# A change to a kernel

A Trainium2 kernel in raw Bass. Each change is traced through the code before it is run; then its result is given, and at the end why.

## The inputs

From the reference program:

~~~python
kernel_name = 'mk_early_fusion_d1_tok_img1024_r4_10bf60'
~~~

The reference program's inputs, by name, type and shape:

~~~text
x: float32 [32, 256, 64, 2]
txt: float32 [32, 77, 256]
L0_tok_log_dt: float32 [256]
L0_tok_inv_A_real: float32 [256, 64]
L0_tok_A_imag: float32 [256, 64]
L0_tok_B_ri: float32 [256, 64, 2]
L0_attn_w_attn: float32 [256, 768]
L0_attn_b_attn: float32 [768]
L0_attn_w_proj: float32 [256, 256]
L0_attn_b_proj: float32 [256]
L0_ffn_ln_g: float32 [256]
L0_ffn_ln_b: float32 [256]
L0_ffn_bn_g: float32 [256]
L0_ffn_bn_b: float32 [256]
L0_ffn_bn_mean: float32 [256]
L0_ffn_bn_var: float32 [256]
L0_ffn_Wr: float32 [256, 8]
L0_ffn_br: float32 [8]
L0_ffn_W_down: float32 [8, 256, 64]
L0_ffn_b_down: float32 [8, 64]
L0_ffn_W_up: float32 [8, 64, 256]
L0_ffn_b_up: float32 [8, 256]
~~~

## The kernel

This version passes the check below. Parts that the changes do not touch are left out, as marked.

~~~python
import concourse.bass as bass
from concourse import mybir
from collections import namedtuple
from contextlib import ExitStack
F32 = mybir.dt.float32
F16 = mybir.dt.float16
BF16 = mybir.dt.bfloat16
U32 = mybir.dt.uint32
ALU = mybir.AluOpType
ACT = mybir.ActivationFunctionType
AX = mybir.AxisListType
P = 128
BATCH, HK, NS, D = 32, 256, 64, 256
TXT = 77
SEQ = HK + TXT
SEQP = 3 * P
HEADS, DH = 16, 16
# ... lines 18 to 23 stand in the diff
HPC = 16
CHUNKS = HP // HPC
LV = 128
SQUARINGS = 7
QT = [(0, TXT), (TXT, TXT + P), (TXT + P, SEQ)]
KT = [(0, 0), (P, P), (2 * P, 2 * P)]
W0, W1, W2 = SEQ, SEQ - P, SEQ - 2 * P
def build_tokens(nc, x, log_dt, inv_a, a_imag, b_ri, scratch):
    x_v = x.rearrange("c (h q) n r -> c h (q n r)", q=2)
    scr_v = scratch.rearrange("c (h q) l -> q c h l", q=2)
    ctx = ExitStack()
    with ctx:
        def sb(name, shape, dt=F32):
            return ctx.enter_context(nc.sbuf_tensor(name, shape, dt))
        def sem(name):
            return ctx.enter_context(nc.semaphore(name))
# ... lines 40 to 64 left out
        tp = ctx.enter_context(nc.psum_tensor("tp", [P, 2, 512], F32))
        kp = [[ctx.enter_context(nc.psum_tensor(f"kp{q}{s}", [P, 4, LV], F32)) for s in range(2)] for q in range(2)]
# ... lines 67 to 89 left out
        LINKS = 1 + 4 * SQUARINGS
# ... lines 91 to 102 left out
        with nc.Block() as block:
            @block.sync
            def _(sp):
# ... lines 106 to 130 left out
            def _(pool):
# ... lines 132 to 134 left out
                pool.affine_select(out=ident[:], in_=ident[:], compare_op=ALU.not_equal, fill=1.0, base=0,
                                   pattern=[[-1, P]], channel_multiplier=1).then_inc(ident_set, 1)
# ... lines 137 to 160 left out
            def _(act):
# ... lines 162 to 172 left out
                def body(k, m, q):
# ... lines 174 to 177 left out
                    for g in range(4):
                        act.wait_ge(k_ready, 4 * k + g + 1)
                        for par in range(2):
                            rows = slice(64 * par, 64 * par + 64)
# ... lines 182 to 184 left out
            def _(dve):
                n = [0]
                def step(ins):
# ... lines 188 to 234 left out
                def body(k, m, q):
                    hs = bass.ds(HPC * k, HPC)
                    base = LINKS * k
# ... lines 238 to 243 left out
                    for s in range(SQUARINGS):
# ... lines 245 to 256 left out
                        ins = dve.tensor_tensor(hi, hi, tmp, ALU.add)
# ... lines 258 to 267 left out
            def _(pe):
                pe.wait_ge(ident_set, 2)
                pe.wait_ge(pre_ready, 4)
                for j in range(4):
                    ins = pe.transpose(tp[:, 0, P * j:P * j + P], pre[:, j].rearrange("p q n -> p (q n)"), ident[:])
# ... lines 273 to 275 left out
                def turn_c(k, m, q):
# ... lines 277 to 279 left out
                    for ri in range(2):
                        for t in range(4):
                            src = xin[q][:, t, :].rearrange("p (f r) -> p r f", r=2)[:, ri, :]
                            ins = pe.transpose(tp[:, ri, P * t:P * t + P], src, ident[:])
                    ins.then_inc(ct_ready, 1)
                turn_c(0, 0, 0)
                def body(k, m, q):
# ... lines 287 to 290 left out
                    for g in range(4):
                        if not (isinstance(k, int) and k == 0 and g < 2):
                            pe.wait_ge(k_taken, 8 * k + 2 * g - 2)
                        pe.sem_inc(pe_passed, 1)
                        for h in range(4 * g, 4 * g + 4):
                            for par in range(2):
                                rows = slice(64 * par, 64 * par + 64)
                                for ri in range(2):
                                    ins = pe.matmul(kp[par][g % 2][rows, h % 4, :],
                                                    a[q][rows, ri, h, :, :].rearrange("p i c -> p (i c)"),
                                                    v[q][rows, ri, h, :], start=ri == 0, stop=ri == 1)
# ... lines 302 to 317 stand in the diff
def batch(m, e):
    return Batch(2 * m + e, m + e // 2, e % 2)
def live(b):
    return not isinstance(b.at, int) or 0 <= b.at < BATCH
# ... lines 322 to 329 left out
def need(eng, sem, count):
    if not isinstance(count, int) or count > 0:
# ... lines 332 to 343 stand in the diff
            k += len(SLICES)
# ... lines 345 to 353 stand in the diff
    with ctx:
        def sb(name, shape, dt=F32):
            return ctx.enter_context(nc.sbuf_tensor(name, shape, dt))
        def sem(name):
            return ctx.enter_context(nc.semaphore(name))
# ... lines 359 to 371 stand in the diff
        lng = sb("lng", [P, CD])
        lnb = sb("lnb", [P, CD])
        bng = sb("bng", [P, CD])
        bnb = sb("bnb", [P, CD])
        bnm = sb("bnm", [P, CD])
        bnv = sb("bnv", [P, CD])
        bns = sb("bns", [P, CD])
        bnt = sb("bnt", [P, CD])
        h = sb("h", [P, 3, D])
        stats = sb("stats", [P, 3, 6])
        mv = sb("mv", [P, 3, 2])
# ... lines 383 to 398 stand in the diff
        h2 = sb("h2", [P, 3, D])
        stats2 = sb("stats2", [P, 3, 6])
# ... lines 401 to 403 left out
        zn = sb("zn", [P, 3, D])
        zt = sb("zt", [P, CD, SEQ])
        zsum = sb("zsum", [P, CD])
        zb = sb("zb", [P, CD])
# ... lines 408 to 414 left out
        wd = sb("wd", [P, CD, HID])
        wu = sb("wu", [HID + 1, D])
        bd = sb("bd", [HID, 1])
        hid = sb("hid", [HID + 1, SEQ])
# ... lines 419 to 432 stand in the diff
        var_ready = sem("var_ready")
        rstd_ready = sem("rstd_ready")
# ... lines 435 to 448 stand in the diff
        stats2_ready = sem("stats2_ready")
        mv2_ready = sem("mv2_ready")
# ... lines 451 to 458 left out
        esum_ready = sem("esum_ready")
        gate_ready = sem("gate_ready")
# ... lines 461 to 467 stand in the diff
                col = "(c p) -> p c"
# ... lines 469 to 475 stand in the diff
                sp.dma_start(brt[:], b_r.unsqueeze(0).broadcast_to([P, EXPERTS])).then_inc(weights_in, 16)
                for dst, src in ((lng, ln_g), (lnb, ln_b), (bng, bn_g), (bnb, bn_b), (bnm, bn_mean), (bnv, bn_var)):
                    sp.dma_start(dst[:], src.rearrange(col, p=P), allow_slow_non_contiguous=True).then_inc(weights_in, 16)
                sp.wait_ge(pool_set, NEED_POOL)
                sp.wait_ge(dve_set, 1)
# ... lines 481 to 483 left out
                def body(m, e):
# ... lines 485 to 489 left out
                        sp.sem_inc(passed["sp"], 1)
                        load(h, b, h_in)
                    b = batch(m, e - 1)
                    if live(b):
                        need(sp, taken["pr2"], b.at)
                        sp.sem_inc(passed["sp"], 1)
                        load(res, b, res_in)
                    b = batch(m, e - 2)
                    if live(b):
                        sp.wait_ge(topi_ready, b.at + 1)
                        sp.sem_inc(passed["sp"], 1)
                        x = sp.value_load(topi[0:1, 0:1], min_val=0, max_val=EXPERTS - 1)
                        one = bass.ds(x, 1)
                        sp.dma_start(wd[:], w_down[one, :, :].rearrange("e (c p) f -> p (e c) f", p=P)).then_inc(expert_in, 16)
# ... lines 504 to 509 stand in the diff
                        sp.dma_start(o[:, 0:HK, :].rearrange("b (t p) l -> p (b t) l", p=P), ob[:, 0:2, :]).then_inc(stored, 16)
                        sp.dma_start(o[:, HK:SEQ, :].rearrange("b p l -> p b l"), ob[0:TXT, 2:3, :]).then_inc(stored, 16)
                iterations(sp, body)
                sp.wait_ge(stored, 32 * BATCH)
            @block.gpsimd
            def _(pool):
# ... lines 516 to 541 stand in the diff
                    pool.sem_inc(passed["pool"], 1)
                    pool.tensor_scalar(var[:], src[:, :, 1], scale, eps, ALU.mult, ALU.add).then_inc(mid, 1)
                    pool.wait_ge(mid, b.at + 1)
                    pool.sem_inc(passed["pool"], 1)
                    pool.tensor_tensor(rstd[:], var[:], minus_half[:, 0:3], ALU.pow).then_inc(ready, 1)
                def body(m, e):
                    now = batch(m, e)
                    for j in range(JOBS):
                        if live(now):
                            p = pr[j % PSLOTS]
# ... lines 552 to 554 left out
                            for ap, pat in ((p[:, 0:2, 0:P], two),
                                            (p[:, 2, :].rearrange("p (a c) -> p a c", c=W1)[:, :, 0:P], two),
                                            (p[:, 0:2, W0:W0 + W2], [[0, 2], [1, W2]])):
                                pool.affine_select(out=ap, in_=ap, compare_op=ALU.is_ge, fill=0.0, base=0,
                                                   pattern=pat, channel_multiplier=-1).then_inc(causal, 1)
                        b = batch(m, e - 1)
                        if j == 3 and live(b):
                            pool.wait_ge(res_in, 32 * b.at + 32)
                            pool.sem_inc(passed["pool"], 1)
                            pool.tensor_tensor(res[:], res[:], bp[:].unsqueeze(1).broadcast_to([P, 3, D]), ALU.add).then_inc(res_ready, 1)
                        if j == 5 and live(batch(m, e + 2)):
                            power(mv, 1.0, EPS, var1, rstd1, batch(m, e + 2), mv_ready, var_ready, rstd_ready)
                        if j == 6 and live(b):
                            power(mv2, 1.0 + EPS, EPS * EPS, var2, rstd2, b, mv2_ready, var2_ready, rstd2_ready)
                power(mv, 1.0, EPS, var1, rstd1, batch(0, 0), mv_ready, var_ready, rstd_ready)
                iterations(pool, body)
            @block.scalar
            def _(act):
# ... lines 573 to 629 stand in the diff
                dve.memset(h[:, 2, :], 0.0)
                dve.memset(res[:, 2, :], 0.0)
                dve.memset(h2[:, 2, :], 0.0)
                dve.memset(on[:, 2, :], 0.0).then_inc(setup_done, 1)
                dve.wait_ge(setup_done, 1)
# ... lines 635 to 650 stand in the diff
                    dve.wait_ge(ready, 3 * b.at + 3)
                    dve.sem_inc(passed["dve"], 1)
                    for t in range(3):
                        dve.bn_aggr(mean_var[:, t, :], stat[:, t, :]).then_inc(done, 1)
                def normalise(dst, src, mean_var, rstd, b, got, done):
                    dve.wait_ge(got, b.at + 1)
                    dve.sem_inc(passed["dve"], 1)
                    for t in range(3):
                        dve.tensor_scalar(dst[:, t, :], src[:, t, :], mean_var[:, t, 0:1], rstd[:, t:t + 1],
                                          ALU.subtract, ALU.mult).then_inc(done, 1)
                def first_norm_stats(b):
# ... lines 662 to 676 stand in the diff
                        dve.tensor_tensor(v[b.par][:, 0:2, :, 0:DH], db[:].rearrange("p (t h d) -> p t h d", t=2, d=DH),
                                          bv[:].unsqueeze(1).broadcast_to([P, 2, HEADS, DH]), ALU.add).then_inc(taken[name], 1)
                    elif name == "v2":
                        dve.wait_ge(made[name], b.at + 1)
                        dve.tensor_tensor(v[b.par][0:TXT, 2, :, 0:DH], db[0:TXT, 0:D].rearrange("p (h d) -> p h d", d=DH),
                                          bv[0:TXT], ALU.add).then_inc(taken[name], 1)
                    elif name in ("ot0", "ot1", "ot2"):
                        t = int(name[2])
# ... lines 685 to 694 stand in the diff
                        dve.tensor_tensor(h2[:, 0:2, :], db[:].rearrange("p (t n) -> p t n", t=2), res[:, 0:2, :],
                                          ALU.add).then_inc(taken[name], 1)
                    elif name == "pr2":
                        dve.wait_ge(made[name], b.at + 1)
                        dve.tensor_tensor(h2[0:TXT, 2, :], db[0:TXT, 0:D], res[0:TXT, 2, :], ALU.add).then_inc(taken[name], 1)
                        dve.wait_ge(taken["pr01"], b.at + 1)
                        dve.wait_ge(taken["pr2"], b.at + 1)
                        statistics(h2, stats2, mv2, b, stats2_ready, mv2_ready)
                    elif name == "rt":
                        dve.wait_ge(made[name], b.at + 1)
# ... lines 705 to 711 left out
                        dve.tensor_scalar(shifted[:], logit[:], top[:, 0:1], None, ALU.subtract).then_inc(shifted_ready, 1)
                    elif name == "fu01":
                        dve.wait_ge(made[name], b.at + 1)
                        need(dve, stored, 32 * b.at)
                        dve.scalar_tensor_tensor(ob[:, 0:2, :], db[:].rearrange("p (t n) -> p t n", t=2), gate[:], h2[:, 0:2, :],
                                                 ALU.mult, ALU.add).then_inc(taken[name], 1)
                    elif name == "fu2":
                        dve.wait_ge(made[name], b.at + 1)
# ... lines 720 to 756 stand in the diff
                            dve.reciprocal(gate[:], esum[:]).then_inc(gate_ready, 1)
                        if j == 2 and live(b):
                            dve.wait_ge(gate_ready, b.at + 1)
                            dve.sem_inc(passed["dve"], 1)
                        b = batch(m, e + 2)
                        if j == 4 and live(b):
                            first_norm_stats(b)
                        if j == 6 and live(b):
# ... lines 765 to 768 left out
                        if j == 7 and live(b):
# ... lines 770 to 772 left out
                            dve.tensor_tensor(zb[:], zb[:], bnt[:], ALU.add).then_inc(zb_ready, 1)
                first_norm_stats(batch(0, 0))
                normalise(xn, h, mv, rstd1, batch(0, 0), rstd_ready, xn_ready)
                iterations(dve, body)
            @block.tensor
            def _(pe):
                pe.wait_ge(pool_set, NEED_POOL)
                pe.wait_ge(dve_set, 1)
# ... lines 781 to 786 stand in the diff
                        c = int(name[2])
                        pe.wait_ge(xn_ready, 3 * b.at + 3)
                        for t in range(3):
# ... lines 790 to 803 stand in the diff
                        for t, (q0, q1) in enumerate(QT):
                            n = q1 - q0
# ... lines 806 to 812 stand in the diff
                        c = int(name[2])
                        for t in range(3):
                            k = tile(t)
# ... lines 816 to 821 stand in the diff
                                ins = pe.matmul(db[0:k.stop - k.start, D * n:D * n + D], ont[:, c, k], wp[:, c, :],
                                                start=c == 0, stop=c == CD - 1)
                    elif name in ("zt0", "zt1"):
                        c = int(name[2])
                        pe.wait_ge(zn_ready, 3 * b.at + 3)
                        for t in range(3):
                            k = tile(t)
                            n = k.stop - k.start
                            ins = pe.transpose(db[:, k], zn[0:n, t, P * c:P * c + P], ident[0:n, 0:n])
                    elif name == "rt":
                        pe.wait_ge(zb_ready, b.at + 1)
                        for c in range(CD):
                            ins = pe.matmul(db[:, 0:EXPERTS], zb[:, c:c + 1].broadcast_to([P, P]), wrt[:, c, :],
# ... lines 835 to 903 stand in the diff
        'L0_ffn_bn_b', 'L0_ffn_bn_mean', 'L0_ffn_bn_var', 'L0_ffn_Wr', 'L0_ffn_br', 'L0_ffn_W_down',
# ... lines 905 to 923 left out
~~~

## The check

Each version is built for the chip and then run in the instruction-level simulator with its race detector on. The run must end, and the outputs must be finite and agree with the reference within bounds. A version can fail by a data race, a semaphore race, a deadlock, NaN or inf, wrong values, a read of memory that it has not written, or a refusal by the build. The simulator fills memory that was never written with NaN and refuses most reads of bytes that still belong to an earlier tile.

## Change 1, to the kernel above

~~~diff
--- before.py
+++ after.py
@@ -18,6 +18,7 @@
 EXPERTS, HID = 8, 64
 EPS = 1e-5
 CD = D // P
+HR = 4 * DH
 MASKED = -30000.0
 EULER = 2.718281828459045
 HP = HK // 2
@@ -302,16 +303,18 @@
                         ins.then_inc(k_ready, 1)
                 chunks(pe, body)
 STEPS = [
-    [("xt0", 1), ("xt1", 1), ("rt", -2)],
-    [("q0", 1), ("k0", 1), ("q1", 1)],
-    [("k1", 1), ("fd", -2), ("v01", 1)],
-    [("fu01", -2), ("nm1", 0), ("fu2", -2)],
-    [("v2", 1), ("ot0", -1), ("ot1", -1)],
-    [("ot2", -1), ("ox0", -1), ("ox1", -1)],
-    [("pr01", -1), ("pr2", -1)],
-    [("nm0", 1), ("zt0", -1), ("zt1", -1)],
+    ["st0", ("xt0", 1, 0), "st1", ("xt1", 1, 1), "sc", ("rt", -2, 0), ("pv3", -1, 1)],
+    ["st0", ("q0", 1, 0), "st1", ("k0", 1, 1), "sc", ("q1", 1, 0)],
+    ["st0", ("k1", 1, 1), "st1", ("fd", -2, 0), "sc", ("pv0", 0, 1)],
+    ["st0", ("nm1", 0, 1), "st1", ("fu01", -2, 0), "sc", ("fu2", -2, 1)],
+    ["st0", ("ot0", -1, 0), "st1", ("ot1", -1, 1), "sc", ("ot2", -1, 0), ("pv1", 0, 1)],
+    ["st0", ("ox0", -1, 0), "st1", ("ox1", -1, 1), "sc", ("pr01", -1, 0), ("pr2", -1, 1)],
+    ["st0", "st1", ("v01", 1, 0), "sc", ("pv2", 0, 1)],
+    ["st0", ("nm0", 1, 0), "st1", ("v2", 1, 1), "sc", ("zt0", -1, 0), ("zt1", -1, 1)],
 ]
-SLICES = [s for step in STEPS for s in step]
+SLICES = [x for step in STEPS for x in step if not isinstance(x, str)]
+ACT_TAKES = ("xt0", "xt1", "q0", "q1", "k0", "k1", "nm0", "nm1", "ox0", "ox1", "zt0", "zt1", "rt", "fd",
+             "pv0", "pv1", "pv2", "pv3")
 JOBS = 8
 PSLOTS = 4
 Batch = namedtuple("Batch", "at half par")
@@ -332,12 +335,9 @@
         eng.wait_ge(sem, count)
 def score_job(m, e, j):
     return (batch(m, e + 1), j - 3) if j >= 3 else (batch(m, e), j + 5)
-def pv_group(m, e, j):
-    if j % 2:
-        return None
-    b, g = (batch(m, e - 1), 3) if j == 0 else (batch(m, e), j // 2 - 1)
-    return (b, g) if live(b) else None
-def slice_before(m, e, k):
+def slice_before(m, e, name):
+    k = [x[0] for x in SLICES].index(name)
+    bank = SLICES[k][2]
     while True:
         k -= 1
         if k < 0:
@@ -345,9 +345,9 @@
             e -= 1
         if e < -1 and isinstance(m, int):
             return None
-        name, d = SLICES[k]
-        if live(batch(m, e + d)):
-            return name, batch(m, e + d)
+        other, d, its = SLICES[k]
+        if its == bank and live(batch(m, e + d)):
+            return other, batch(m, e + d)
 def build_layer(nc, scratch, txt, w_attn, b_attn, w_proj, b_proj, ln_g, ln_b, bn_g, bn_b, bn_mean, bn_var,
                 w_r, b_r, w_down, b_down, w_up, b_up, out):
     ctx = ExitStack()
@@ -359,13 +359,15 @@
         ident = sb("ident", [P, P])
         ident16 = sb("ident16", [P, P], BF16)
         later = sb("later", [P, P], BF16)
-        pick = sb("pick", [P, 8, P], BF16)
         minus_half = sb("minus_half", [P, 4])
-        halves = sb("halves", [P, 8])
+        band = sb("band", [P, 8])
+        band2 = sb("band2", [P, 4])
         wa = sb("wa", [P, CD, 3 * D])
         wp = sb("wp", [P, CD, D])
         wrt = sb("wrt", [P, CD, EXPERTS])
-        bqk = sb("bqk", [P, 4])
+        bqk = sb("bqk", [HR, 8])
+        wah = sb("wah", [P, CD, 3 * D], F16)
+        wal = sb("wal", [P, CD, 3 * D], F16)
         bv = sb("bv", [P, HEADS, DH])
         bp = sb("bp", [P, D])
         brt = sb("brt", [P, EXPERTS])
@@ -383,16 +385,19 @@
         var1 = sb("var1", [P, 3])
         rstd1 = sb("rstd1", [P, 3])
         xn = sb("xn", [P, 3, D])
-        xnt = sb("xnt", [P, CD, SEQ])
-        qs = [sb(f"qs{q}", [P, CD, 2, SEQ], F16) for q in range(2)]
-        ks = sb("ks", [P, CD, 2, SEQ], F16)
-        km = [sb(f"km{q}", [P, HEADS, 2, SEQP], F16) for q in range(2)]
+        xh = sb("xh", [P, CD, SEQ], F16)
+        xl = sb("xl", [P, CD, SEQ], F16)
+        qa = [sb(f"qa{q}", [P, 4, SEQ], F16) for q in range(2)]
+        qb = [sb(f"qb{q}", [P, 4, SEQ], F16) for q in range(2)]
+        kh = sb("kh", [P, 4, SEQ], F16)
+        kl = sb("kl", [HR, 4, SEQ], F16)
+        ka = [sb(f"ka{q}", [P, HEADS, SEQP], F16) for q in range(2)]
+        kb = [sb(f"kb{q}", [P, HEADS, SEQP], F16) for q in range(2)]
         v = [sb(f"v{q}", [P, 3, HEADS, 2 * DH]) for q in range(2)]
         mx = [sb(f"mx{u}", [P, 3, P]) for u in range(2)]
-        nmt = [sb(f"nmt{u}", [P, SEQ], BF16) for u in range(2)]
         pr = [sb(f"pr{s}", [P, 3, W0 + W2]) for s in range(PSLOTS)]
         ot = [sb(f"ot{q}", [P, 4, SEQ]) for q in range(2)]
-        rden = sb("rden", [P, HEADS])
+        rden = sb("rden", [P, 3, HEADS])
         on = sb("on", [P, 3, D])
         ont = sb("ont", [P, CD, SEQ])
         res = sb("res", [P, 3, D])
@@ -419,14 +424,14 @@
         ob = sb("ob", [P, 3, D])
         st = ctx.enter_context(nc.psum_tensor("st", [P, 3, 512], F32))
         sc = ctx.enter_context(nc.psum_tensor("sc", [P, 3, 512], F32))
-        otp = ctx.enter_context(nc.psum_tensor("otp", [P, 512], F32))
-        db = ctx.enter_context(nc.psum_tensor("db", [P, 512], F32))
+        banks = [ctx.enter_context(nc.psum_tensor(f"shared{q}", [P, 512], F32)) for q in range(2)]
+        bank_of = {n: banks[q] for n, _, q in SLICES}
         weights_in = sem("weights_in")
         pool_set = sem("pool_set")
         dve_set = sem("dve_set")
         setup_done = sem("setup_done")
-        made = {n: sem(f"made_{n}") for n, _ in SLICES}
-        taken = {n: sem(f"taken_{n}") for n, _ in SLICES}
+        made = {n: sem(f"made_{n}") for n, _, _ in SLICES}
+        taken = {n: sem(f"taken_{n}") for n, _, _ in SLICES}
         h_in = sem("h_in")
         stats_ready = sem("stats_ready")
         mv_ready = sem("mv_ready")
@@ -435,14 +440,16 @@
         xn_ready = sem("xn_ready")
         qh_ready = sem("qh_ready")
         kh_ready = sem("kh_ready")
+        xh_ready = sem("xh_ready")
+        nm_half = sem("nm_half")
+        kh_twice = [sem(f"kh_twice{c}") for c in range(2)]
+        qh_twice = sem("qh_twice")
         km_ready = sem("km_ready")
         sc_ready = sem("sc_ready")
         mx_ready = sem("mx_ready")
         st_ready = sem("st_ready")
         exp_done = sem("exp_done")
         causal = sem("causal")
-        pv_done = sem("pv_done")
-        ot_taken = sem("ot_taken")
         rden_ready = sem("rden_ready")
         res_in = sem("res_in")
         res_ready = sem("res_ready")
@@ -461,7 +468,7 @@
         expert_in = sem("expert_in")
         stored = sem("stored")
         passed = {n: sem(f"passed_{n}") for n in ("sp", "pool", "dve", "pe")}
-        NEED_POOL = 14
+        NEED_POOL = 15
         with nc.Block() as block:
             @block.sync
             def _(sp):
@@ -469,7 +476,7 @@
                 sp.dma_start(wa[:], w_attn.rearrange("(c p) n -> p c n", p=P)).then_inc(weights_in, 16)
                 sp.dma_start(wp[:], w_proj.rearrange("(c p) n -> p c n", p=P)).then_inc(weights_in, 16)
                 sp.dma_start(wrt[:], w_r.rearrange("(c p) n -> p c n", p=P)).then_inc(weights_in, 16)
-                sp.dma_start(bqk[:], b_attn[0:2 * D].rearrange(col, p=P), allow_slow_non_contiguous=True).then_inc(weights_in, 16)
+                sp.dma_start(bqk[:], b_attn[0:2 * D].rearrange("(c r) -> r c", r=HR), allow_slow_non_contiguous=True).then_inc(weights_in, 16)
                 sp.dma_start(bv[:].rearrange("p h d -> p (h d)"),
                              b_attn[2 * D:3 * D].unsqueeze(0).broadcast_to([P, D])).then_inc(weights_in, 16)
                 sp.dma_start(bp[:], b_proj.unsqueeze(0).broadcast_to([P, D])).then_inc(weights_in, 16)
@@ -504,6 +511,17 @@
                         sp.dma_start(bd[:], b_down[one, :].rearrange("e f -> f e"), allow_slow_non_contiguous=True).then_inc(expert_in, 16)
                         sp.dma_start(wu[0:HID, :], w_up[one, :, :].rearrange("e f d -> (e f) d")).then_inc(expert_in, 16)
                         sp.dma_start(wu[HID:HID + 1, :], b_up[one, :]).then_inc(expert_in, 16)
+                    nxt = batch(m, e + 1)
+                    if live(nxt):
+                        for c in range(2):
+                            sp.wait_ge(kh_ready, 4 * nxt.at + 2 * c + 2)
+                            sp.sem_inc(passed["sp"], 1)
+                            sp.dma_start(kh[HR:P, 2 * c:2 * c + 2, :], kh[0:HR, 2 * c:2 * c + 2, :]).then_inc(kh_twice[c], 16)
+                            if c == 0:
+                                sp.wait_ge(qh_ready, 4 * nxt.at + 4)
+                                sp.sem_inc(passed["sp"], 1)
+                                sp.dma_start(qb[nxt.par][0:HR], qa[nxt.par][0:HR]).then_inc(qh_twice, 16)
+                    if live(b):
                         sp.wait_ge(taken["fu2"], b.at + 1)
                         sp.sem_inc(passed["sp"], 1)
                         o = out[bass.ds(b.at, 1), :, :]
@@ -516,26 +534,32 @@
                 pool.memset(ident[:], 0.0).then_inc(pool_set, 1)
                 pool.memset(ident16[:], 0.0).then_inc(pool_set, 1)
                 pool.memset(later[:], 0.0).then_inc(pool_set, 1)
-                pool.memset(pick[:], 1.0).then_inc(pool_set, 1)
                 pool.memset(minus_half[:], -0.5).then_inc(pool_set, 1)
-                pool.memset(halves[:], 1.0).then_inc(pool_set, 1)
+                pool.memset(band[:], 1.0).then_inc(pool_set, 1)
+                pool.wait_ge(pool_set, 5)
+                pool.memset(kb[0][HR:P], 1.0).then_inc(pool_set, 1)
                 pool.wait_ge(pool_set, 6)
                 for t in (ident, ident16):
                     pool.affine_select(out=t[:], in_=t[:], compare_op=ALU.not_equal, fill=1.0, base=0,
                                        pattern=[[-1, P]], channel_multiplier=1).then_inc(pool_set, 1)
                 pool.affine_select(out=later[:], in_=later[:], compare_op=ALU.is_ge, fill=MASKED, base=0,
                                    pattern=[[-1, P]], channel_multiplier=1).then_inc(pool_set, 1)
-                pool.affine_select(out=pick[:], in_=pick[:], compare_op=ALU.is_equal, fill=0.0, base=0,
-                                   pattern=[[-1, 8], [0, P]], channel_multiplier=1).then_inc(pool_set, 1)
-                pool.affine_select(out=halves[:], in_=halves[:], compare_op=ALU.is_ge, fill=0.0, base=0,
+                for q in range(2):
+                    pool.wait_ge(pool_set, 9 + q)
+                    rows = kb[1 - q][HR:P].rearrange("p (c r) k -> p c r k", r=4)
+                    src = kb[0][HR:P].rearrange("p (c r) k -> p c r k", r=4)
+                    pool.affine_select(out=rows, in_=src, compare_op=ALU.is_equal, fill=0.0, base=0,
+                                       pattern=[[0, 4], [-1, 4], [0, SEQP]], channel_multiplier=1).then_inc(pool_set, 1)
+                pool.wait_ge(pool_set, 11)
+                pool.affine_select(out=band[:], in_=band[:], compare_op=ALU.is_ge, fill=0.0, base=0,
                                    pattern=[[-DH, 8]], channel_multiplier=1).then_inc(pool_set, 1)
-                pool.wait_ge(pool_set, 11)
-                pool.affine_select(out=halves[:], in_=halves[:], compare_op=ALU.is_ge, fill=0.0, base=DH - 1,
+                pool.wait_ge(pool_set, 12)
+                pool.affine_select(out=band[:], in_=band[:], compare_op=ALU.is_ge, fill=0.0, base=DH - 1,
                                    pattern=[[DH, 8]], channel_multiplier=-1).then_inc(pool_set, 1)
                 pool.wait_ge(dve_set, 1)
                 pool.wait_ge(weights_in, 13 * 16)
                 pool.tensor_scalar(bns[:], bnv[:], 1.0, EPS, ALU.mult, ALU.add).then_inc(pool_set, 1)
-                pool.wait_ge(pool_set, 13)
+                pool.wait_ge(pool_set, 14)
                 pool.tensor_tensor(bns[:], bns[:], minus_half[:, 0:CD], ALU.pow).then_inc(pool_set, 1)
                 def power(src, scale, eps, var, rstd, b, got, mid, ready):
                     pool.wait_ge(got, 3 * b.at + 3)
@@ -573,57 +597,57 @@
                 act.wait_ge(dve_set, 1)
                 act.wait_ge(pool_set, NEED_POOL)
                 def take(name, b):
+                    db = bank_of[name]
+                    act.wait_ge(made[name], b.at + 1)
                     if name in ("xt0", "xt1"):
-                        act.wait_ge(made[name], b.at + 1)
-                        act.copy(xnt[:, int(name[2]), :], db[:, 0:SEQ]).then_inc(taken[name], 1)
+                        act.copy(xh[:, int(name[2]), :], db[:, 0:SEQ]).then_inc(xh_ready, 1)
                     elif name in ("q0", "q1"):
-                        c = int(name[1])
-                        act.wait_ge(made[name], b.at + 1)
-                        act.activation(qs[b.par][:, c, 0, :], db[:, 0:SEQ], ACT.Identity, bias=bqk[:, c:c + 1]).then_inc(qh_ready, 1)
+                        for c in (2 * int(name[1]), 2 * int(name[1]) + 1):
+                            act.activation(qa[b.par][0:HR, c, :], db[HR * (c % 2):HR * (c % 2) + HR, 0:SEQ], ACT.Identity,
+                                           bias=bqk[:, c:c + 1]).then_inc(qh_ready, 1)
                     elif name in ("k0", "k1"):
-                        c = int(name[1])
-                        act.wait_ge(made[name], b.at + 1)
-                        need(act, km_ready, HEADS * b.at)
-                        act.activation(ks[:, c, 0, :], db[:, 0:SEQ], ACT.Identity, bias=bqk[:, 2 + c:3 + c]).then_inc(kh_ready, 1)
+                        need(act, km_ready, 2 * HEADS * b.at)
+                        for c in (2 * int(name[1]), 2 * int(name[1]) + 1):
+                            act.activation(kh[0:HR, c, :], db[HR * (c % 2):HR * (c % 2) + HR, 0:SEQ], ACT.Identity,
+                                           bias=bqk[:, 4 + c:5 + c]).then_inc(kh_ready, 1)
                     elif name in ("nm0", "nm1"):
-                        act.wait_ge(made[name], b.at + 1)
-                        act.mul(nmt[int(name[2])][:], db[:, 0:SEQ], -1.0).then_inc(taken[name], 1)
+                        c = 2 * int(name[2])
+                        act.mul(qb[b.par][HR:HR + 32, c, :], db[HR:HR + 32, 0:SEQ], -1.0).then_inc(nm_half, 1)
+                        act.mul(qb[b.par][HR:HR + 32, c + 1, :], db[HR + 32:P, 0:SEQ], -1.0).then_inc(taken[name], 1)
                     elif name in ("ox0", "ox1"):
-                        act.wait_ge(made[name], b.at + 1)
                         act.copy(ont[:, int(name[2]), :], db[:, 0:SEQ]).then_inc(taken[name], 1)
                     elif name in ("zt0", "zt1"):
                         c = int(name[2])
-                        act.wait_ge(made[name], b.at + 1)
                         act.activation(zt[:, c, :], db[:, 0:SEQ], ACT.Identity, bias=lnb[:, c:c + 1], scale=lng[:, c:c + 1],
                                        accum_out=zsum[:, c:c + 1]).then_inc(taken[name], 1)
                     elif name == "rt":
                         act.wait_ge(shifted_ready, b.at + 1)
                         act.activation(expd[:], shifted[:], ACT.Exp, accum_out=esum[:]).then_inc(esum_ready, 1)
                     elif name == "fd":
-                        act.wait_ge(made[name], b.at + 1)
                         act.activation(hid[0:HID, :], db[0:HID, 0:SEQ], ACT.Relu, bias=bd[:]).then_inc(taken[name], 1)
+                    elif name[0:2] == "pv":
+                        act.copy(ot[b.par][:, int(name[2]), :], db[:, 0:SEQ]).then_inc(taken[name], 1)
+                def exps(b, j):
+                    p = pr[j % PSLOTS]
+                    act.wait_ge(st_ready, JOBS * b.at + j + 1)
+                    need(act, made[f"pv{(j - 4) % JOBS // 2}"], b.at + (1 if j >= 4 else 0))
+                    act.activation(p[:, 0:2, :], st[:, 0:2, 0:W0 + W2], ACT.Exp).then_inc(exp_done, 1)
+                    act.activation(p[:, 2, :], st[:, 2, 0:2 * W1], ACT.Exp).then_inc(exp_done, 1)
                 def body(m, e):
-                    now = batch(m, e)
                     for j in range(JOBS):
-                        slices = [(n, batch(m, e + d)) for n, d in STEPS[j] if live(batch(m, e + d))]
-                        if live(now):
-                            p = pr[j % PSLOTS]
-                            act.wait_ge(st_ready, JOBS * now.at + j + 1)
-                            need(act, pv_done, 4 * now.at + j // 2 - 1)
-                            act.activation(p[:, 0:2, :], st[:, 0:2, 0:W0 + W2], ACT.Exp).then_inc(exp_done, 1)
-                            act.activation(p[:, 2, :], st[:, 2, 0:2 * W1], ACT.Exp).then_inc(exp_done, 1)
-                        for n, b in slices:
-                            take(n, b)
-                        g = pv_group(m, e, j)
-                        if g is not None:
-                            b, g = g
-                            act.wait_ge(pv_done, 4 * b.at + g + 1)
-                            act.copy(ot[b.par][:, g, :], otp[:, 0:SEQ]).then_inc(ot_taken, 1)
+                        for item in STEPS[j]:
+                            if item == "st1" and live(batch(m, e)):
+                                exps(batch(m, e), j)
+                            elif not isinstance(item, str) and live(batch(m, e + item[1])):
+                                if item[0] in ACT_TAKES:
+                                    take(item[0], batch(m, e + item[1]))
                 iterations(act, body)
             @block.vector
             def _(dve):
                 for q in range(2):
-                    dve.memset(km[q][:], 0.0)
+                    dve.memset(ka[q][:], 0.0)
+                    dve.memset(kb[q][0:HR], 0.0)
+                    dve.memset(qb[q][:], 0.0)
                     dve.memset(v[q][:], 0.0)
                     dve.memset(mx[q][:], 0.0)
                 dve.memset(hid[HID:HID + 1, :], 1.0)
@@ -635,16 +659,21 @@
                 for q in range(2):
                     dve.memset(v[q][:, :, :, DH:DH + 1], 1.0)
                 dve.wait_ge(weights_in, 13 * 16)
-                dve.tensor_scalar(bqk[:, 0:2], bqk[:, 0:2], 0.25, None, ALU.mult)
-                dve.tensor_scalar(wa[:, :, 0:D], wa[:, :, 0:D], 0.25, None, ALU.mult).then_inc(dve_set, 1)
+                dve.tensor_scalar(bqk[:, 0:4], bqk[:, 0:4], 0.25, None, ALU.mult)
+                dve.tensor_scalar(wa[:, :, 0:D], wa[:, :, 0:D], 0.25, None, ALU.mult).then_inc(setup_done, 1)
+                dve.wait_ge(setup_done, 2)
+                dve.tensor_copy(wah[:], wa[:]).then_inc(setup_done, 1)
+                dve.wait_ge(setup_done, 3)
+                dve.tensor_tensor(wal[:], wa[:], wah[:], ALU.subtract).then_inc(dve_set, 1)
                 dve.wait_ge(pool_set, NEED_POOL)
+                dve.tensor_tensor(band2[:], band[:, 0:4], band[:, 4:8], ALU.add)
                 dve.tensor_tensor(bns[:], bns[:], bng[:], ALU.mult).then_inc(setup_done, 1)
-                dve.wait_ge(setup_done, 2)
+                dve.wait_ge(setup_done, 4)
                 dve.tensor_tensor(bnt[:], bns[:], bnm[:], ALU.mult).then_inc(setup_done, 1)
-                dve.wait_ge(setup_done, 3)
+                dve.wait_ge(setup_done, 5)
                 dve.tensor_tensor(bnt[:], bnb[:], bnt[:], ALU.subtract)
                 dve.tensor_scalar(bns[:], bns[:], 1.0 / SEQ, None, ALU.mult).then_inc(setup_done, 1)
-                dve.wait_ge(setup_done, 4)
+                dve.wait_ge(setup_done, 6)
                 def statistics(src, stat, mean_var, b, ready, done):
                     for t in range(3):
                         dve.bn_stats(stat[:, t, :], src[:, t, :]).then_inc(ready, 1)
@@ -662,15 +691,24 @@
                     dve.wait_ge(h_in, 32 * b.at + 32)
                     statistics(h, stats, mv, b, stats_ready, mv_ready)
                 def take(name, b):
-                    if name in ("q0", "q1"):
-                        c = int(name[1])
-                        dve.wait_ge(qh_ready, 2 * b.at + c + 1)
-                        dve.scalar_tensor_tensor(qs[b.par][:, c, 1, :], db[:, 0:SEQ], bqk[:, c:c + 1], qs[b.par][:, c, 0, :],
-                                                 ALU.add, ALU.subtract).then_inc(taken[name], 1)
+                    db = bank_of[name]
+                    if name in ("xt0", "xt1"):
+                        c = int(name[2])
+                        dve.wait_ge(xh_ready, 2 * b.at + c + 1)
+                        dve.tensor_tensor(xl[:, c, :], db[:, 0:SEQ], xh[:, c, :], ALU.subtract).then_inc(taken[name], 1)
+                    elif name in ("q0", "q1"):
+                        c = 2 * int(name[1])
+                        dve.wait_ge(qh_ready, 4 * b.at + c + 2)
+                        dve.scalar_tensor_tensor(qa[b.par][HR:P, c, :], db[0:HR, 0:SEQ], bqk[:, c:c + 1], qa[b.par][0:HR, c, :],
+                                                 ALU.add, ALU.subtract)
+                        dve.scalar_tensor_tensor(qa[b.par][HR:P, c + 1, :], db[HR:P, 0:SEQ], bqk[:, c + 1:c + 2],
+                                                 qa[b.par][0:HR, c + 1, :], ALU.add, ALU.subtract).then_inc(taken[name], 1)
                     elif name in ("k0", "k1"):
-                        c = int(name[1])
-                        dve.wait_ge(kh_ready, 2 * b.at + c + 1)
-                        dve.scalar_tensor_tensor(ks[:, c, 1, :], db[:, 0:SEQ], bqk[:, 2 + c:3 + c], ks[:, c, 0, :],
+                        c = 2 * int(name[1])
+                        dve.wait_ge(kh_ready, 4 * b.at + c + 2)
+                        dve.scalar_tensor_tensor(kl[:, c, :], db[0:HR, 0:SEQ], bqk[:, 4 + c:5 + c], kh[0:HR, c, :],
+                                                 ALU.add, ALU.subtract)
+                        dve.scalar_tensor_tensor(kl[:, c + 1, :], db[HR:P, 0:SEQ], bqk[:, 5 + c:6 + c], kh[0:HR, c + 1, :],
                                                  ALU.add, ALU.subtract).then_inc(taken[name], 1)
                     elif name == "v01":
                         dve.wait_ge(made[name], b.at + 1)
@@ -685,10 +723,10 @@
                         n = TXT if t == 2 else P
                         o = db[0:n, :].rearrange("p (h d) -> p h d", d=2 * DH)
                         dve.wait_ge(made[name], b.at + 1)
-                        dve.reciprocal(rden[0:n, :], o[:, :, DH]).then_inc(rden_ready, 1)
+                        dve.reciprocal(rden[0:n, t, :], o[:, :, DH]).then_inc(rden_ready, 1)
                         dve.wait_ge(rden_ready, 3 * b.at + t + 1)
                         dve.tensor_tensor(on[0:n, t, :].rearrange("p (h d) -> p h d", d=DH), o[:, :, 0:DH],
-                                          rden[0:n, :].unsqueeze(2).broadcast_to([n, HEADS, DH]), ALU.mult).then_inc(taken[name], 1)
+                                          rden[0:n, t, :].unsqueeze(2).broadcast_to([n, HEADS, DH]), ALU.mult).then_inc(taken[name], 1)
                     elif name == "pr01":
                         dve.wait_ge(res_ready, b.at + 1)
                         dve.wait_ge(made[name], b.at + 1)
@@ -720,37 +758,37 @@
                         dve.scalar_tensor_tensor(ob[0:TXT, 2, :], db[0:TXT, 0:D], gate[0:TXT], h2[0:TXT, 2, :],
                                                  ALU.mult, ALU.add).then_inc(taken[name], 1)
                 def keys_of_head(b, hd):
-                    c, r = hd // 8, hd % 8
-                    rows = slice(32 * (r // 2), 32 * (r // 2) + 32)
-                    if r == 0:
-                        dve.wait_ge(taken[f"k{c}"], b.at + 1)
-                    dve.tensor_scalar(km[b.par][rows, hd, :, 0:SEQ], ks[rows, c, :, :], halves[rows, r:r + 1], None,
+                    c, r = hd // 4, hd % 4
+                    if hd % 8 == 0:
+                        dve.wait_ge(taken[f"k{hd // 8}"], b.at + 1)
+                        dve.wait_ge(kh_twice[hd // 8], 16 * b.at + 16)
+                    dve.tensor_scalar(ka[b.par][:, hd, 0:SEQ], kh[:, c, :], band2[:, r:r + 1], None, ALU.mult).then_inc(km_ready, 1)
+                    dve.tensor_scalar(kb[b.par][0:HR, hd, 0:SEQ], kl[:, c, :], band2[0:HR, r:r + 1], None,
                                       ALU.mult).then_inc(km_ready, 1)
                 def maxima(m, e, j):
                     b, jb = score_job(m, e, j)
                     if not live(b):
                         return
-                    c = 2 * (jb % 4)
+                    c = HR + 32 * (jb % 4 // 2) + 2 * (jb % 2)
                     rows = mx[jb // 4]
                     dve.wait_ge(sc_ready, JOBS * b.at + jb + 1)
                     dve.reduce_max(rows[:, 2, c:c + 2], sc[:, 0:2, 0:W0], AX.X).then_inc(mx_ready, 1)
                     dve.reduce_max(rows[0:TXT, 0, c:c + 2], sc[0:TXT, 0:2, W0:W0 + W2], AX.X).then_inc(mx_ready, 1)
                     dve.reduce_max(rows[:, 1, c:c + 2], sc[:, 2, 0:2 * W1].rearrange("p (a c) -> p a c", a=2),
                                    AX.X).then_inc(mx_ready, 1)
+                spread = {2: (0,), 3: (1,), 4: (2, 3), 5: (4,), 6: (5,), 7: (6, 7)}
                 def body(m, e):
                     for j in range(JOBS):
-                        slices = [(n, batch(m, e + d)) for n, d in STEPS[j]]
-                        for k, (n, b) in enumerate(slices):
-                            if k == 2:
+                        for item in STEPS[j]:
+                            if item == "sc":
                                 maxima(m, e, j)
-                            if live(b):
-                                take(n, b)
+                            elif not isinstance(item, str) and live(batch(m, e + item[1])):
+                                take(item[0], batch(m, e + item[1]))
                         b = batch(m, e + 1)
-                        if live(b) and 2 <= j <= 5:
-                            for hd in range(4 * (j - 2), 4 * (j - 2) + 4):
-                                keys_of_head(b, hd)
-                        if len(slices) < 3:
-                            maxima(m, e, j)
+                        if live(b):
+                            for pair in spread.get(j, ()):
+                                keys_of_head(b, 2 * pair)
+                                keys_of_head(b, 2 * pair + 1)
                         b = batch(m, e - 2)
                         if j == 1 and live(b):
                             dve.wait_ge(esum_ready, b.at + 1)
@@ -781,6 +819,7 @@
                 def tile(t):
                     return slice(P * t, min(P * t + P, SEQ))
                 def make(name, b, before):
+                    db = bank_of[name]
                     if before is not None:
                         pe.wait_ge(taken[before[0]], before[1].at + 1)
                     if name in ("xt0", "xt1"):
@@ -790,14 +829,18 @@
                             ins = pe.transpose(db[:, P * t:P * t + P], xn[:, t, P * c:P * c + P], ident[:])
                     elif name in ("q0", "q1", "k0", "k1"):
                         col = (D if name[0] == "k" else 0) + P * int(name[1])
+                        pe.wait_ge(taken["xt1"], b.at + 1)
                         for c in range(CD):
-                            ins = pe.matmul(db[:, 0:SEQ], wa[:, c, col:col + P], xnt[:, c, :], start=c == 0, stop=c == CD - 1)
+                            for n, (w, x) in enumerate(((wah, xh), (wah, xl), (wal, xh))):
+                                ins = pe.matmul(db[:, 0:SEQ], w[:, c, col:col + P], x[:, c, :],
+                                                start=c + n == 0, stop=c * n == 2)
                     elif name in ("v01", "v2"):
                         for n, t in enumerate((0, 1) if name == "v01" else (2,)):
                             k = tile(t)
                             for c in range(CD):
-                                ins = pe.matmul(db[0:k.stop - k.start, D * n:D * n + D], xnt[:, c, k], wa[:, c, 2 * D:3 * D],
-                                                start=c == 0, stop=c == CD - 1)
+                                for i, (x, w) in enumerate(((xh, wah), (xh, wal), (xl, wah))):
+                                    ins = pe.matmul(db[0:k.stop - k.start, D * n:D * n + D], x[:, c, k], w[:, c, 2 * D:3 * D],
+                                                    start=c + i == 0, stop=c * i == 2)
                     elif name in ("nm0", "nm1"):
                         u = int(name[2])
                         pe.wait_ge(mx_ready, 3 * (JOBS * b.at + 4 * u + 4))
@@ -806,7 +849,7 @@
                             ins = pe.transpose(db[:, q0:q1], mx[u][0:n, t, :], ident[0:n, 0:n])
                     elif name in ("ot0", "ot1", "ot2"):
                         k = tile(int(name[2]))
-                        pe.wait_ge(ot_taken, 4 * b.at + 4)
+                        pe.wait_ge(taken["pv3"], b.at + 1)
                         for g in range(4):
                             ins = pe.transpose(db[0:k.stop - k.start, P * g:P * g + P], ot[b.par][:, g, k], ident[:])
                     elif name in ("ox0", "ox1"):
@@ -816,6 +859,7 @@
                             n = k.stop - k.start
                             ins = pe.transpose(db[:, k], on[0:n, t, P * c:P * c + P], ident[0:n, 0:n])
                     elif name in ("pr01", "pr2"):
+                        pe.wait_ge(taken["ox1"], b.at + 1)
                         for n, t in enumerate((0, 1) if name == "pr01" else (2,)):
                             k = tile(t)
                             for c in range(CD):
@@ -835,69 +879,64 @@
                                             start=c == 0, stop=c == CD - 1)
                     elif name == "fd":
                         pe.wait_ge(expert_in, 64 * b.at + 64)
+                        pe.wait_ge(taken["zt1"], b.at + 1)
                         for c in range(CD):
                             ins = pe.matmul(db[0:HID, 0:SEQ], wd[:, c, :], zt[:, c, :], start=c == 0, stop=c == CD - 1)
                     elif name in ("fu01", "fu2"):
                         for n, t in enumerate((0, 1) if name == "fu01" else (2,)):
                             k = tile(t)
                             ins = pe.matmul(db[0:k.stop - k.start, D * n:D * n + D], hid[:, k], wu[:], start=True, stop=True)
+                    elif name[0:2] == "pv":
+                        g = int(name[2])
+                        if g == 0:
+                            pe.wait_ge(taken["v2"], b.at + 1)
+                        pe.wait_ge(causal, 3 * (JOBS * b.at + 2 * g + 2))
+                        pe.sem_inc(passed["pe"], 1)
+                        for n, (_, q0) in enumerate(KT):
+                            for a in range(4):
+                                p = pr[(2 * g + a // 2) % PSLOTS]
+                                aa = a % 2
+                                src = (p[:, aa, 0:W0], p[:, 2, W1 * aa:W1 * aa + W1], p[:, aa, W0:W0 + W2])[n]
+                                ins = pe.matmul(db[32 * a:32 * a + 32, q0:SEQ], v[b.par][:, n, 4 * g + a, :], src,
+                                                start=n == 0, stop=n == 2)
                     ins.then_inc(made[name], 1)
                 def scores_t(b, j, a):
                     hd = 2 * j + a
-                    c = hd // 8
+                    c = hd // 4
                     if a == 0:
                         if j % 4 == 0:
                             pe.wait_ge(taken[f"nm{j // 4}"], b.at + 1)
+                            pe.wait_ge(qh_twice, 16 * b.at + 16)
                         need(pe, exp_done, 2 * (JOBS * b.at + j))
                     for (k0, q0), o in zip(KT, (st[:, a, 0:W0], st[:, 2, W1 * a:W1 * a + W1], st[:, a, W0:W0 + W2])):
-                        pe.matmul(o, pick[:, hd % 8, :], nmt[c][:, q0:SEQ], start=True, stop=False)
-                        for kp, qp in ((0, 0), (0, 1), (1, 0)):
-                            ins = pe.matmul(o, km[b.par][:, hd, kp, k0:k0 + P], qs[b.par][:, c, qp, q0:SEQ],
-                                            start=False, stop=kp == 1)
+                        pe.matmul(o, ka[b.par][:, hd, k0:k0 + P], qa[b.par][:, c, q0:SEQ], start=True, stop=False)
+                        ins = pe.matmul(o, kb[b.par][:, hd, k0:k0 + P], qb[b.par][:, c, q0:SEQ], start=False, stop=True)
                     if a == 1:
                         ins.then_inc(st_ready, 1)
                 def scores(b, j):
-                    pe.wait_ge(km_ready, HEADS * b.at + 2 * j + 2)
+                    pe.wait_ge(km_ready, 2 * HEADS * b.at + 4 * j + 4)
                     need(pe, mx_ready, 3 * (JOBS * b.at + j))
                     for a in range(2):
                         hd = 2 * j + a
                         for (q0, q1), o in zip(QT, (sc[0:TXT, a, W0:W0 + W2], sc[:, 2, W1 * a:W1 * a + W1], sc[:, a, 0:W0])):
                             n = q1 - q0
                             pe.matmul(o[:, q0:q1], ident16[:, 0:n], later[:, 0:n], start=True, stop=False, skip_group_check=True)
-                            ins = pe.matmul(o, qs[b.par][:, hd // 8, 0, q0:q1], km[b.par][:, hd, 0, 0:q1],
+                            ins = pe.matmul(o, qa[b.par][:, hd // 4, q0:q1], ka[b.par][:, hd, 0:q1],
                                             start=False, stop=True, skip_group_check=True)
                     ins.then_inc(sc_ready, 1)
-                def values(b, g):
-                    pe.wait_ge(causal, 3 * (JOBS * b.at + 2 * g + 2))
-                    need(pe, ot_taken, 4 * b.at + g)
-                    pe.sem_inc(passed["pe"], 1)
-                    for n, (_, q0) in enumerate(KT):
-                        for a in range(4):
-                            p = pr[(2 * g + a // 2) % PSLOTS]
-                            aa = a % 2
-                            src = (p[:, aa, 0:W0], p[:, 2, W1 * aa:W1 * aa + W1], p[:, aa, W0:W0 + W2])[n]
-                            ins = pe.matmul(otp[32 * a:32 * a + 32, q0:SEQ], v[b.par][:, n, 4 * g + a, :], src,
-                                            start=n == 0, stop=n == 2)
-                    ins.then_inc(pv_done, 1)
                 def body(m, e):
                     now = batch(m, e)
                     for j in range(JOBS):
-                        at = sum(len(s) for s in STEPS[:j])
-                        for k in range(3):
-                            if k < 2 and live(now):
-                                scores_t(now, j, k)
-                            if k == 2:
+                        for item in STEPS[j]:
+                            if item == "sc":
                                 b, jb = score_job(m, e, j)
                                 if live(b):
                                     scores(b, jb)
-                            if k < len(STEPS[j]):
-                                name, d = STEPS[j][k]
-                                b = batch(m, e + d)
-                                if live(b):
-                                    make(name, b, slice_before(m, e, at + k))
-                        g = pv_group(m, e, j)
-                        if g is not None:
-                            values(*g)
+                            elif isinstance(item, str):
+                                if live(now):
+                                    scores_t(now, j, int(item[2]))
+                            elif live(batch(m, e + item[1])):
+                                make(item[0], batch(m, e + item[1]), slice_before(m, e, item[0]))
                 iterations(pe, body)
 _INS = ['x', 'txt', 'L0_tok_log_dt', 'L0_tok_inv_A_real', 'L0_tok_A_imag', 'L0_tok_B_ri', 'L0_attn_w_attn',
         'L0_attn_b_attn', 'L0_attn_w_proj', 'L0_attn_b_proj', 'L0_ffn_ln_g', 'L0_ffn_ln_b', 'L0_ffn_bn_g',
~~~

### Trace

1. The diff, hunk by hunk:
 - `HR = 64` is added. `STEPS` now holds `st0`/`st1`/`sc` markers and 27 slices with a bank index. `pv_group` goes, and `slice_before` follows one bank.
 - SBUF: `pick`, `halves`, `xnt`, `qs`, `ks`, `km`, `nmt` go. `band`, `band2`, `wah`, `wal`, `xh`, `xl`, `qa`, `qb`, `kh`, `kl`, `ka`, `kb` come; `bqk` becomes [64, 8] and `rden` gains a t axis.
 - PSUM: `otp` and `db` become `banks[0..1]`. Semaphores `xh_ready`, `nm_half`, `kh_twice[2]`, `qh_twice` and `made`/`taken` of `pv0` to `pv3` come; `pv_done`, `ot_taken` go. `NEED_POOL` is 15.
 - SP gains three SBUF copies per batch. Pool setup, ACT takes, DVE setup, takes, keys and maxima, and the PE slices and scores are rewritten.

2. Setup counts. Pool: five memsets (5), `kb[0][HR:P]` (6), two idents (8), `later` (9), two kb selects (10, 11), band twice (12, 13), `bns` twice (14, 15). Its waits 9+q, 11, 12, 14 match, and 15 equals `NEED_POOL`. DVE `setup_done`: memset 1, `wa` 2, `wah` 3, `bns` 4, `bnt` 5, `bns` 6; waits 1 to 6 match. `wal` carries `dve_set`, before DVE waits for Pool, so Pool's `dve_set` wait closes no cycle. The kb memsets split at partition 64 (Pool above, DVE below) and are disjoint. `band2` carries no increment, but the following DVE op does, and wait 6 comes before any use.

3. Does the mask algebra hold? `band[p, r]` is 1 for 16r <= p < 16r+16; `band2` folds columns r and r+4, so head r selects rows 16r.. of both halves. `ka` then masks (kh, kh) against `qa` = (q hi, q lo). `kb` rows 0-63 hold kl against `qb` rows 0-63, q hi. The select with `[[0,4],[-1,4],[0,SEQP]]` leaves a one on row 64+r for head hd%4 = r, counting partitions from the slice's start; the Trainium skill does not say how that count starts. Maxima columns are 64, 66, 96, 98, so transposed rows 64-67 are heads 0-3 and 96-99 heads 4-7. The two `act.mul` lines put both at qb rows 64-67 of c and c+1. Row 64+r carries minus the maximum of head r, as needed. Other qb rows are zero from the memset or from zeroed mx columns.

4. Operands. The q low half reads PSUM at 0 or 64 and SBUF `qa`/`bqk` at 0, and writes at 64. There is one PSUM tensor input, and the SBUF inputs share start 0, which avoids the Trainium skill's Vector-engine warning about inputs starting in different quadrants. Stop flags `c*n == 2` fire only at c=1, n=2. PSUM is 3+3+2 = 8 banks. SBUF growth is about 11 KB: kb, ka, wah, wal and others near 74 KB against 63 KB removed. The total is about 157 KiB, far from the limit.

5. Who fills kh[64:128]? `kh_twice[c]` follows `kh_ready >= 4n+2c+2`, two increments per k slice: n=0 gives 2 and 4, n=31 gives 126 and 128. `keys_of_head` waits at hd 0 and 8 for 16b+16. Can a second copy on one semaphore overlap the first? ACT's next k0 needs `km_ready >= 32*b.at`, which DVE reaches only after waiting on both copies; so no, and the old reads of both halves are done too. The qb copy waits for `qh_ready` 4n+4. Its predecessor was awaited by PE at `j % 4 == 0` before `made["q1"]`, so that closes too.

6. With two banks, waits implied by the single bank vanish. Each consumer:
 - q0 needs xh and xl: explicit `taken["xt1"]`, and DVE order brings xt0.
 - ox0 has no explicit wait for `on`. Its previous slice in bank 0 is ot2, so `taken["ot2"]` covers ot0 and ot1 by DVE order.
 - pr01: explicit ox1. fd: explicit zt1. fu01: previous in bank 0 is fd, so `hid` is ready.
 - pv0: explicit v2. ot0: explicit pv3, with earlier pv copies in ACT's FIFO.
 - scores for batch 1 job 0: `km_ready >= 36`, and DVE's q takes precede its keys, so the low half is present. kb is counted by the same semaphore.

7. Bank hand-over. Bank 1 runs xt1, pv3, k0, k1, pv0, nm1, fu2, ot1, pv1, ox1, pr2, pv2, v2, zt1; the rest sit in bank 0. PE waits on the predecessor's `taken`. For xt, q and k, ACT reads first and DVE waits for `xh_ready`, `qh_ready` or `kh_ready` of both halves, so the two never read one bank together. `taken["rt"]` lies in lines left out. In the final iteration fu2 finds zt1 one trip back; in the first, `None` stops it.

8. Probability slots. `exps` job 0 awaits `made["pv2"]` of the previous batch, job 2 pv3, job 4 pv0 of this batch (b+1), job 6 pv1. pv0 is made in step 2 and pv1 in step 4, before steps 4 and 6. pv3(-1) in step 0 precedes job 2. The slots j%4 agree: pv2 reads jobs 4 and 5, slots 0 and 1.

9. Could the order hang? Key pairs: step 2 makes 0, 3: 1, 4: 2 and 3, 5: 4, 6: 5, 7: 6 and 7. Score job 0 runs at step 3, job 3 at 6, job 4 at 7, job 5 at the next step 0; each pair is earlier. nm1 at step 3 needs job 7, whose maxima DVE ran in step 2 before its keys. nm0 at step 7 needs job 3 from step 6. SP waits topi (step 0), issues the expert loads that fd needs, then waits k0, q1 (step 1), k1 (step 2), fu2 (step 3), in stream order. No cycle appears.

10. Reuse: `xh` for the next batch is written after `made["xt0"]`, and PE completes v2 earlier in order. `qa`, `qb`, `ka`, `kb`, `v` and `ot` alternate by parity, with the reader two batches back behind a later `made`.

11. Forecast: no fault traced. The riskiest new access is PE's ox0 read of `on` across two banks, closed by the bank-0 predecessor `("ot2", -1, 0)` and its `taken` wait. The remaining doubt is the partition count in the kb select and the lines left out.

Verdict before the run: it passes the check (chance of passing: 85 in 100).

### Result

The version passed the check.

## Why change 1 passed

A near version failed with a semaphore race:

~~~text
SemaphoreRace: DVE (I-3439) waits for semaphore $193 kh_twice >= 16, which can be met by SP (I-1632) (incremented it to 16) and also by SP (I-1638) (incremented it to 32): on hardware the wait may pass after either.
~~~

From that version to this one:

~~~diff
--- before.py
+++ after.py
@@ -398,5 +398,5 @@
         pr = [sb(f"pr{s}", [P, 3, W0 + W2]) for s in range(PSLOTS)]
         ot = [sb(f"ot{q}", [P, 4, SEQ]) for q in range(2)]
-        rden = sb("rden", [P, HEADS])
+        rden = sb("rden", [P, 3, HEADS])
         on = sb("on", [P, 3, D])
         ont = sb("ont", [P, CD, SEQ])
@@ -443,5 +443,5 @@
         xh_ready = sem("xh_ready")
         nm_half = sem("nm_half")
-        kh_twice = sem("kh_twice")
+        kh_twice = [sem(f"kh_twice{c}") for c in range(2)]
         qh_twice = sem("qh_twice")
         km_ready = sem("km_ready")
@@ -517,5 +517,5 @@
                             sp.wait_ge(kh_ready, 4 * nxt.at + 2 * c + 2)
                             sp.sem_inc(passed["sp"], 1)
-                            sp.dma_start(kh[HR:P, 2 * c:2 * c + 2, :], kh[0:HR, 2 * c:2 * c + 2, :]).then_inc(kh_twice, 16)
+                            sp.dma_start(kh[HR:P, 2 * c:2 * c + 2, :], kh[0:HR, 2 * c:2 * c + 2, :]).then_inc(kh_twice[c], 16)
                             if c == 0:
                                 sp.wait_ge(qh_ready, 4 * nxt.at + 4)
@@ -724,8 +724,8 @@
                         o = db[0:n, :].rearrange("p (h d) -> p h d", d=2 * DH)
                         dve.wait_ge(made[name], b.at + 1)
-                        dve.reciprocal(rden[0:n, :], o[:, :, DH]).then_inc(rden_ready, 1)
+                        dve.reciprocal(rden[0:n, t, :], o[:, :, DH]).then_inc(rden_ready, 1)
                         dve.wait_ge(rden_ready, 3 * b.at + t + 1)
                         dve.tensor_tensor(on[0:n, t, :].rearrange("p (h d) -> p h d", d=DH), o[:, :, 0:DH],
-                                          rden[0:n, :].unsqueeze(2).broadcast_to([n, HEADS, DH]), ALU.mult).then_inc(taken[name], 1)
+                                          rden[0:n, t, :].unsqueeze(2).broadcast_to([n, HEADS, DH]), ALU.mult).then_inc(taken[name], 1)
                     elif name == "pr01":
                         dve.wait_ge(res_ready, b.at + 1)
@@ -762,5 +762,5 @@
                     if hd % 8 == 0:
                         dve.wait_ge(taken[f"k{hd // 8}"], b.at + 1)
-                        dve.wait_ge(kh_twice, 32 * b.at + 2 * hd + 16)
+                        dve.wait_ge(kh_twice[hd // 8], 16 * b.at + 16)
                     dve.tensor_scalar(ka[b.par][:, hd, 0:SEQ], kh[:, c, :], band2[:, r:r + 1], None, ALU.mult).then_inc(km_ready, 1)
                     dve.tensor_scalar(kb[b.par][0:HR, hd, 0:SEQ], kl[:, c, :], band2[0:HR, r:r + 1], None,
~~~

The spot that could most easily break is the pair of SBUF copies filling `kh[HR:P]`. SP issues the c = 0 copy, then waits only on `qh_ready` and `kh_ready`, never on the copy's completion, so both can be in flight. In the near version both incremented one `kh_twice`, and DVE waited for `32 * b.at + 2 * hd + 16`: 16 at head 0, 32 at head 8. The message says the wait for 16 can be met by either SP increment, to 16 or to 32; the instructions are likely the c = 0 and c = 1 copies of batch 0.

The Trainium skill's DMA page gives the rule: a DMA's 16 increments come from engines that finish independently, so two DMAs in flight on one semaphore can fill the count before the first has landed. It asks for one semaphore per in-flight slot.

Here `kh_twice[c]` with `.then_inc(kh_twice[c], 16)` and `dve.wait_ge(kh_twice[hd // 8], 16 * b.at + 16)` gives each copy its own count. Across batches, `need(act, km_ready, 2 * HEADS * b.at)` holds back the next `kh` write, and so the next copy, until DVE has passed both waits. `qh_twice` has one copy per batch. The `rden` lines are not named by the message. The chip was not run.

The trace in hindsight. Step 5 decided it: it asked whether a second copy on one semaphore can overlap the first and closed that with the `km_ready` wait and the two per-c waits. It did not dwell on the two copies within one batch, which the near version shows to be the danger, and step 11 named `on` as the riskiest access instead. Two places rested on open matters: `taken["rt"]` in step 7, in left-out lines, and in step 3 the partition count of the `kb` select. For the simulator, the result shows that neither makes this version fail.

To carry over. When a change adds several DMA copies that can be in flight together, check that no two of them increment one semaphore whose intermediate count is waited on, and that each semaphore's next copy is held behind the previous wait or behind the increments that this wait counted.
